# A change to a kernel

A Trainium2 kernel in Tile for eight cores. Each change is traced through the code before it is run; then its result is given, and at the end why.

## The inputs

From the reference program:

~~~python
kernel_name = 'mk_hybrid_d1_jaxref_r8_ecb210'
~~~

The reference program's inputs, by name, type and shape, before any split over the cores:

~~~text
L0_attn_a_x: bfloat16 [4, 1024, 128]
L0_attn_a_Wk: bfloat16 [128, 128]
L0_attn_a_Wq: bfloat16 [128, 128]
L0_attn_a_Wv: bfloat16 [128, 128]
L0_attn_a_Wo: bfloat16 [128, 128]
L0_attn_a_bo: bfloat16 [128]
L0_attn_a_kln_w: bfloat16 [8]
L0_attn_a_kln_b: bfloat16 [8]
L0_attn_a_qln_w: bfloat16 [8]
L0_attn_a_qln_b: bfloat16 [8]
L0_attn_b_ternary_factor_u: bfloat16 [1024, 128]
L0_attn_b_ternary_factor_v: bfloat16 [1024, 128]
L0_ffn_ln1_g: bfloat16 [128]
L0_ffn_ln1_b: bfloat16 [128]
L0_ffn_attn_w: bfloat16 [128, 128]
L0_ffn_ln2_g: bfloat16 [128]
L0_ffn_ln2_b: bfloat16 [128]
L0_ffn_gate_w: bfloat16 [8, 128]
L0_ffn_gate_proj: bfloat16 [8, 512, 128]
L0_ffn_up_proj: bfloat16 [8, 512, 128]
L0_ffn_down_proj: bfloat16 [8, 128, 512]
~~~

## The kernel

This version passes the check below. Parts that the changes do not touch are left out, as marked.

~~~python
from functools import partial as F_
from itertools import chain
import ml_dtypes
import numpy as np
import concourse.tile as tile
from concourse import bass, mybir
from concourse.kernels.custom_comms.operand import DstId, remote_transfer
from concourse.libnrt import (
    PhysicalAddress,
    get_dma_mask_from_physical,
    logical_to_physical_core_id,
)
F32 = mybir.dt.float32
BF = mybir.dt.bfloat16
HF = mybir.dt.float16
AF = mybir.ActivationFunctionType
ALU = mybir.AluOpType
AX = mybir.AxisListType
ET = mybir.EngineType
EPS = 1e-5
GROUPS = [list(range(8))]
SAFE = 75.0
def input_shard_spec():
    return {
        "L0_attn_a_x": (("core_a", "core_b"), None, None),
        "L0_attn_b_ternary_factor_u": ("hbm", None),
        "L0_attn_b_ternary_factor_v": ("hbm", None),
    }
# ... lines 29 to 46 left out
def kernel(tc, ins, outs):
    nc = tc.nc
    out = outs[0][:]
    W = {k[3:]: v[:] for k, v in ins.items()}
# ... lines 51 to 54 left out
    V, S, G, PE = nc.vector, nc.scalar, nc.gpsimd, nc.tensor
    from contextlib import ExitStack
    with ExitStack() as st:
        con = st.enter_context(tc.tile_pool(name="con", bufs=1))
        psF = st.enter_context(tc.tile_pool(name="psF", bufs=2, space=bass.MemoryType.PSUM))
        psV = st.enter_context(tc.tile_pool(name="psV", bufs=4, space=bass.MemoryType.PSUM))
        sm = st.enter_context(tc.tile_pool(name="sm", bufs=2))
        pd = st.enter_context(tc.tile_pool(name="pd", bufs=2, space=bass.MemoryType.DRAM))
        pstk = ExitStack()
        pf1 = pstk.enter_context(tc.tile_pool(name="pf", bufs=2))
        rst = ExitStack()
        raw = rst.enter_context(tc.tile_pool(name="raw", bufs=1))
        def vps(shape, dt=F32, nm="v"):
            return psV.tile(shape, dt, name=nm, tag="v")
        def fps(nm="f"):
            return psF.tile([128, 2, 512], F32, name=nm, tag="f")
        S.preload_act_table_set("natural_log_exp_and_others")
        xall = raw.tile([128, 8, 128], BF, name="xall")
        nc.sync.dma_start(out=xall[:, 0:4], in_=x[0, 0:512].rearrange("(n p) e -> p n e", p=128))
        nc.scalar.dma_start(out=xall[:, 4:8], in_=x[0, 512:1024].rearrange("(n p) e -> p n e", p=128))
        epst = con.tile([128, 1], F32, name="epst")
        mhalf = con.tile([128, 16], F32, name="mhalf")
        V.memset(epst[:], EPS)
        V.memset(mhalf[:], -0.5)
        einv = con.tile([128, 2], F32, name="einv")
        V.memset(einv[:], float(np.exp(-1.0)))
        LD = nc.sync.dma_start
        ident = con.tile([128, 128], BF, name="ident")
        LD(out=ident[:], in_=nc.inline_tensor(cst["ident"], name="c_ident")[:])
        identh = con.tile([128, 128], HF, name="identh")
        V.tensor_copy(out=identh[:], in_=ident[:])
        wqk = raw.tile([128, 2, 128], BF, name="wqk")
        LD(out=wqk[:, 1], in_=W["attn_a_Wk"])
        LD(out=wqk[:, 0], in_=W["attn_a_Wq"])
        hblk = raw.tile([128, 128], BF, name="hblk")
        LD(out=hblk[:], in_=nc.inline_tensor(cst["hblk"], name="c_hblk")[:])
        wv = raw.tile([128, 128], BF, name="wv")
        LD(out=wv[:], in_=W["attn_a_Wv"])
        hmask = raw.tile([128, 24], BF, name="hmask")
        LD(out=hmask[:], in_=nc.inline_tensor(cst["hmask"], name="c_hmask")[:])
        prm = raw.tile([128, 4, 8], BF, name="prm")
        for i, nm in enumerate(("qln_w", "qln_b", "kln_w", "kln_b")):
            LD(out=prm[:, i], in_=W["attn_a_" + nm].unsqueeze(0).broadcast_to([128, 8]))
        qkp = raw.tile([128, 4], F32, name="qkp")
        causal2 = raw.tile([128, 2, 64], BF, name="causal2")
        LD(out=causal2[:], in_=nc.inline_tensor(cst["causal"], name="c_causal")[:].rearrange("o p f -> p o f"))
        causal = raw.tile([128, 2, 32], BF, name="causal")
# ... lines 102 to 105 left out
        aw = raw.tile([128, 128], BF, name="aw")
        LD(out=aw[:], in_=W["ffn_attn_w"])
        gw = raw.tile([8, 128], BF, name="gw")
        LD(out=gw[:], in_=W["ffn_gate_w"])
        wgn = raw.tile([128, 32, 128], BF, name="wgn")
        wun = raw.tile([128, 32, 128], BF, name="wun")
        wdn = raw.tile([128, 8, 512], BF, name="wdn")
        lnp = con.tile([128, 4], BF, name="lnp")
        wo = raw.tile([128, 128], BF, name="wo")
        bo = raw.tile([128, 128], BF, name="bo")
        id32t = con.tile([128, 128], F32, name="id32t")
        xq = raw.tile([128, 2, 2, 128], BF, name="xq")
# ... lines 118 to 135 left out
        fun = con.tile([128, 4, 128], BF, name="fun")
        fvn = con.tile([128, 4, 128], BF, name="fvn")
        LD(out=fun[:], in_=fu.rearrange("(n p) e -> p n e", p=128))
        LD(out=fvn[:], in_=fv.rearrange("(n p) e -> p n e", p=128))
        lnp32 = con.tile([128, 4], F32, name="lnp32")
        xo = con.tile([128, 2, 2, 256], HF, name="xo")
        xr = [con.tile([128, 256], HF, name=f"xr{m}") for m in range(2)]
        gr = [con.tile([128, 256], HF, name=f"gr{m}") for m in range(2)]
        gs = [con.tile([128, 256], HF, name=f"gs{m}") for m in range(2)]
        orv = [con.tile([128, 8, 256], BF, name=f"orv{m}") for m in range(2)]
        omine = [con.tile([128, 256], BF, name=f"omine{m}") for m in range(2)]
        wgT = con.tile([128, 32, 128], HF, name="wgT")
        wuT = con.tile([128, 32, 128], HF, name="wuT")
        wdT = con.tile([128, 32, 128], HF, name="wdT")
        awT = con.tile([128, 128], HF, name="awT")
        gwT = con.tile([128, 8], F32, name="gwT")
        fuT = con.tile([128, 4, 128], HF, name="fuT")
        fvT = con.tile([128, 4, 128], HF, name="fvT")
        def prep_small():
            tp = vps([128, 1024], BF)
            PE.transpose(tp[:, 0:128], aw[:], ident[:])
            PE.transpose(tp[:, 128:136], gw[:], ident[0:8, 0:8])
            V.tensor_copy(out=awT[:], in_=tp[:, 0:128])
            V.tensor_copy(out=gwT[:], in_=tp[:, 128:136])
            V.tensor_copy(out=lnp32[:], in_=lnp[:])
            yield
        def prep_weights(lo, hi):
            wdnv = wdn[:].rearrange("h e (c i) -> h (e c) i", c=4)
            for o in range(lo, hi):
                for src, dst in ((wgn, wgT), (wun, wuT), (wdnv, wdT)):
                    tp = vps([128, 8, 128], BF)
                    for i in range(8):
                        PE.transpose(tp[:, i], src[:, 8 * o + i], ident[:])
                        if i == 3:
                            yield
                    V.tensor_copy(out=dst[:, 8 * o : 8 * o + 8], in_=tp[:])
                    yield
        def prep_b():
            tp = vps([128, 8, 128], BF)
            for i in range(4):
                PE.transpose(tp[:, i], fun[:, i], ident[:])
                PE.transpose(tp[:, 4 + i], fvn[:, i], ident[:])
                if i == 1:
                    yield
            V.tensor_copy(out=fuT[:], in_=tp[:, 0:4])
            V.tensor_copy(out=fvT[:], in_=tp[:, 4:8])
            yield
        def bn(xt, nb, nm):
            s6 = sm.tile([128, nb, 6], F32, name="s6" + nm)
            mv = sm.tile([128, nb, 2], F32, name="mv" + nm)
            for i in range(nb):
                V.bn_stats(out=s6[:, i], in_=xt[:, i])
            for i in range(nb):
                V.bn_aggr(out=mv[:, i], in_=s6[:, i])
            return mv
        x1 = con.tile([128, 4, 128], F32, name="x1")
        x2 = con.tile([128, 4, 128], F32, name="x2")
        A = {}
        SC = float(1.0 / np.sqrt(8.0))
        def attn_setup(pa):
            wm = sm.tile([128, 32], F32, name="wm")
# ... lines 197 to 199 left out
            A["wqkc"] = pa.tile([128, 2, 128], HF, name="wqkc")
# ... lines 201 to 205 left out
            pm = sm.tile([128, 4, 8], F32, name="pm")
# ... lines 207 to 210 left out
            A["wqm"] = sm.tile([128, 2, 16], F32, name="wqm")
# ... lines 212 to 215 left out
            A["kT"] = pa.tile([128, 1024], HF, name="kT")
            A["qm"] = pa.tile([128, 16, 2, 256], HF, name="qm")
            A["va"] = pa.tile([128, 8, 16, 9], BF, name="va")
            V.memset(A["va"][:, :, :, 8:9], 1.0)
            A["xb"] = pa.tile([128, 4, 128], F32, name="xb")
        def guard(pa):
            s2 = sm.tile([128, 4, 8], F32, name="g_s2")
            V.tensor_tensor(out=s2[:], in0=prm[:], in1=prm[:], op=ALU.mult)
            t = sm.tile([128, 4], F32, name="g_t")
# ... lines 225 to 231 left out
            A["flag"] = sm.tile([128, 1], mybir.dt.int32, name="flag")
            V.tensor_scalar(out=A["flag"][:], in0=t[:, 3:4], scalar1=0.0, scalar2=None, op0=ALU.is_equal)
            A["xs"] = pa.tile([128, 4, 128], F32, name="xs")
            G.memset(A["xs"][:], 0.0)
        def attn_true_max(pa):
            kT, qm, va = A["kT"], A["qm"], A["va"]
            mk = pa.tile([128, 2, 512], BF, name="mk_n")
# ... lines 239 to 242 left out
            ss = pa.tile([128, 1024], F32, name="ss")
            Ps = pa.tile([128, 1024], BF, name="Ps")
            PT = pa.tile([128, 8, 128], BF, name="PT")
            mx = pa.tile([128, 2], F32, name="mx")
            os_ = pa.tile([128, 128], HF, name="os")
            osT = pa.tile([128, 128], HF, name="osT")
# ... lines 249 to 286 left out
        def attn_pro(pa, m):
            xm = xall[:, 4 * m : 4 * m + 4]
            mv = bn(xm, 4, "0")
            rs = sm.tile([128, 4], F32, name="rs0")
# ... lines 291 to 295 left out
            xn = pa.tile([128, 4, 128], HF, name=f"xn{m}")
# ... lines 297 to 303 left out
            xnT = pa.tile([128, 512], HF, name=f"xnT{m}")
            V.tensor_copy(out=xnT[:], in_=tp[:].rearrange("p n e -> p (n e)"))
            yield
            if m == 0:
                kq = fps("kq")
                kk, kq_ = kq[:, 0], kq[:, 1, 0:256]
            else:
                kk, kq_ = vps([128, 512], F32, "kk")[:], vps([128, 256], F32, "kq_")[:]
            PE.matmul(kk, lhsT=A["wqkc"][:, 1], rhs=xnT[:], start=True, stop=True)
            PE.matmul(
# ... lines 314 to 320 left out
            sq = pa.tile([128, 768], HF, name=f"sq{m}")
            for lo, hi, src in parts:
                S.activation(sq[:, lo:hi], src, AF.Square, scale=0.25)
            yield
            lv = pa.tile([128, 768], F32, name=f"lv{m}")
            for lo, hi, _ in parts:
                vp = vps([128, hi - lo], F32, "vp")
                PE.matmul(vp[:], lhsT=hblk[:], rhs=sq[:, lo:hi], start=True, stop=True)
                S.activation(lv[:, lo:hi], vp[:], AF.Ln, bias=epst[:])
                S.activation(lv[:, lo:hi], lv[:, lo:hi], AF.Exp, scale=-0.5)
            yield
            A["fin", m] = (parts, lv, xnT)
            yield
        def attn_fin(pa, m):
            parts, lv, xnT = A["fin", m]
            z = pa.tile([128, 768], HF, name=f"z{m}")
            for lo, hi, src in parts:
                V.tensor_tensor(out=z[:, lo:hi], in0=src, in1=lv[:, lo:hi], op=ALU.mult)
            V.tensor_scalar(
                out=A["kT"][:, 512 * m : 512 * m + 512], in0=z[:, 0:512], scalar1=qkp[:, 2:3], scalar2=qkp[:, 3:4],
                op0=ALU.mult, op1=ALU.add,
            )
            for j in (10, 11, 12, 13, 14, 15, 0, 1, 2, 3, 4, 5, 6, 7, 8, 9):
                (G if j >= 10 else V).tensor_scalar(
                    out=A["qm"][:, j, m], in0=z[:, 512:768], scalar1=A["wqm"][:, 0, j : j + 1],
                    scalar2=A["wqm"][:, 1, j : j + 1], op0=ALU.mult, op1=ALU.add,
                )
                if j in (0, 3, 6):
                    yield
            yield
            vv = vps([128, 4, 128])
            for i in range(4):
                PE.matmul(vv[:, i], lhsT=xnT[:, 128 * i : 128 * i + 128], rhs=wv[:], start=True, stop=True)
# ... lines 354 to 357 left out
        def resid():
            for m in range(2):
                G.tensor_tensor(
                    out=A["xb"][:, 2 * m : 2 * m + 2], in0=xq[:, m],
                    in1=bo[:].unsqueeze(1).broadcast_to([128, 2, 128]), op=ALU.add,
                )
                G.tensor_tensor(
                    out=A["xb"][:, 2 * m : 2 * m + 2], in0=A["xb"][:, 2 * m : 2 * m + 2],
                    in1=A["xs"][:, 2 * m : 2 * m + 2], op=ALU.add,
                )
            yield
        def p_tile(pp, kd):
            P = pp.tile([128, 32, 128], BF, name="P")
            if kd > 0:
                G.memzero(P[:, :, 0 : 32 * kd])
            return P
        def attn_scores(pp, fill):
# ... lines 375 to 377 left out
            def do_av(m, bs, kb, Pv, hs):
                av = A["av", m, bs]
                A["left", m, bs] -= len(hs)
                for h in hs:
                    for i in range(len(bs)):
                        PE.matmul(
                            av[:, i, h, 0:9], lhsT=Pv[:, h, i], rhs=va[:, kb, h], start=(m, bs) not in started,
                            stop=(kb == 4 * m + 3), skip_group_check=True,
                        )
                        started.add((m, bs))
            slot = 0
            for m, bs in ((0, (0, 1)), (1, (0,)), (1, (1,))):
                nb, b0 = len(bs), bs[0]
                A["av", m, bs] = vps([128, nb, 16, 16], F32, "av")
                A["left", m, bs] = 16 * (4 * m + 4)
                for kb in range(4 * m + 4):
                    kd = kb - 4 * m
                    qlo = 32 * kd if kd > 0 else 0
                    n = 128 - qlo
                    if m == 0:
                        P = A["P0"][kb]
                    else:
                        if kb % 2 == 0:
                            P2 = pp.tile([128, 32, 128], BF, name="P")
                        P = P2[:, 16 * (kb % 2) : 16 * (kb % 2) + 16]
# ... lines 403 to 405 left out
                    for hp in range(16 // nh):
# ... lines 407 to 422 left out
                        slot += 1
                        for _ in range(max(nh * nb // 8, 2 if len(todo) > 4 else 1)):
                            if todo and todo[0][0] <= slot - (3 if kb < 7 else 1):
                                todo.pop(0)[1]()
                        fill(m, b0, kb, hp)
                    if kd >= 0:
# ... lines 429 to 434 left out
                    k = 8 // nb
                    todo += [(slot, F_(do_av, m, bs, kb, Pv, range(k * c, k * c + k))) for c in range(16 // k)]
            return todo
        def attn_tail(m, bs=(0, 1), x=0):
            nb = len(bs)
            n0 = 2 * m + bs[0]
            av = A["av", m, bs]
            rc = sm.tile([128, nb, 16], F32, name="rc")
            V.reciprocal(out=rc[:], in_=av[:, :, :, 8])
            o = sm.tile([128, nb, 128], HF, name="o")
# ... lines 445 to 449 left out
            yield
            tp = vps([128, nb, 128], HF)
            for i in range(nb):
                PE.transpose(tp[:, i], o[:, i], identh[:])
            oT = sm.tile([128, nb, 128], HF, name="oT")
            V.tensor_copy(out=oT[:], in_=tp[:])
            for _ in range(1 + x):
                yield
            po = vps([128, nb, 128])
            for i in range(nb):
                PE.matmul(po[:, i], lhsT=oT[:, i], rhs=wo[:], start=True, stop=True)
            V.tensor_tensor(out=x1[:, n0 : n0 + nb], in0=po[:], in1=A["xb"][:, n0 : n0 + nb], op=ALU.add)
            yield
        def rstd(out_, in_, n, act_rs):
            if act_rs:
                S.activation(out_, in_, AF.Ln)
                S.activation(out_, out_, AF.Exp, scale=-0.5)
            else:
                with tc.high_priority():
                    G.tensor_tensor(out=out_, in0=in_, in1=mhalf[:, 0:n], op=ALU.pow)
        def ffn_pro(pf, xf, R, i0=0, nb=2, act=False, w=3, x=0):
            if not R:
                R["acc"] = pf.tile([128, 2, 128], F32, name="acc")
                R["tT"] = pf.tile([128, 256], HF, name="tT")
                R["cw"] = sm.tile([128, 2, 8], F32, name="cw")
# ... lines 475 to 477 left out
            vv = sm.tile([128, 2, nb], F32, name="vv")
            V.tensor_scalar(out=vv[:, 0], in0=mv[:, :, 1], scalar1=EPS, scalar2=None, op0=ALU.add)
            V.tensor_scalar(
                out=vv[:, 1], in0=mv[:, :, 1], scalar1=1.0 + EPS, scalar2=EPS * EPS, op0=ALU.mult, op1=ALU.add
            )
            rr = sm.tile([128, 2, nb], F32, name="rr")
# ... lines 484 to 486 left out
            l1 = pf.tile([128, nb, 128], HF, name="l1")
# ... lines 488 to 492 left out
            for _ in range(1 + x):
                yield
            tp = vps([128, nb, 128], HF)
            for i in range(nb):
                PE.transpose(tp[:, i], l1[:, i], identh[:])
            nm = sm.tile([128, nb], F32, name="nm")
            V.tensor_tensor(out=nm[:], in0=mv[:, :, 0], in1=rr[:, 0], op=ALU.mult)
            l1T = pf.tile([128, nb, 128], HF, name="l1T")
            V.tensor_scalar(
                out=l1T[:], in0=tp[:], scalar1=lnp32[:, 0:1], scalar2=lnp32[:, 1:2], op0=ALU.mult, op1=ALU.add
            )
            for _ in range(1 + x):
                yield
            hp = vps([128, nb, 128])
            for i in range(nb):
                PE.matmul(hp[:, i], lhsT=l1T[:, i], rhs=awT[:], start=True, stop=True)
            h = pf.tile([128, nb, 128], F32, name="h")
            for i in range(nb):
                V.scalar_tensor_tensor(
                    out=h[:, i], in0=xt[:, i], scalar=rr[:, 0, i : i + 1], in1=hp[:, i], op0=ALU.mult, op1=ALU.add
                )
            mv2 = bn(h, nb, "g")
            r2 = sm.tile([128, nb], F32, name="r2")
            V.tensor_scalar(out=r2[:], in0=mv2[:, :, 1], scalar1=EPS, scalar2=None, op0=ALU.add)
            rstd(r2[:], r2[:], nb, False)
            for _ in range(w):
                yield
            t0 = pf.tile([128, nb, 128], F32, name="t0")
            for i in range(nb):
# ... lines 522 to 524 left out
                )
            G.tensor_tensor(out=acc, in0=h[:], in1=xt, op=ALU.add)
            for i in range(nb):
                G.tensor_scalar(out=acc[:, i], in0=acc[:, i], scalar1=nm[:, i : i + 1], scalar2=None, op0=ALU.subtract)
            for _ in range(1 + x):
                yield
            tq = vps([128, nb, 128])
            for i in range(nb):
                PE.transpose(tq[:, i], t0[:, i], id32t[:])
            tqf = tq[:].rearrange("p n e -> p (n e)")
            tT32 = pf.tile([128, 128 * nb], F32, name="tT32")
            V.tensor_scalar(out=tT, in0=tqf, scalar1=lnp32[:, 2:3], scalar2=lnp32[:, 3:4], op0=ALU.mult, op1=ALU.add)
            S.activation(tT32[:], tqf, AF.Identity, bias=lnp32[:, 3:4], scale=lnp32[:, 2:3])
            R["n"] = R.get("n", 0) + nb
            yield
            yield
            lp = vps([128, nb, 8])
            for i in range(nb):
                PE.matmul(lp[:, i], lhsT=tT32[:, 128 * i : 128 * i + 128], rhs=gwT[:], start=True, stop=True)
            lg = sm.tile([128, nb, 8], F32, name="lg")
            V.tensor_copy(out=lg[:], in_=lp[:])
            top = sm.tile([128, nb, 8], F32, name="top")
            for i in range(nb):
                V.max(out=top[:, i], in_=lg[:, i])
            mk = sm.tile([128, nb, 8], F32, name="mk")
            V.tensor_tensor(out=mk[:], in0=lg[:], in1=top[:, :, 1:2].broadcast_to([128, nb, 8]), op=ALU.is_ge)
            if act:
                s12 = sm.tile([128, nb, 1], F32, name="s12")
                V.tensor_tensor(out=s12[:], in0=top[:, :, 0:1], in1=top[:, :, 1:2], op=ALU.add)
                V.scalar_tensor_tensor(
                    out=cw, in0=lg[:], scalar=2.0, in1=s12[:].broadcast_to([128, nb, 8]),
# ... lines 556 to 558 left out
                yield
                V.tensor_scalar(out=cw, in0=cw, scalar1=0.5, scalar2=0.5, op0=ALU.mult, op1=ALU.add)
                V.tensor_tensor(out=cw, in0=cw, in1=mk[:], op=ALU.mult)
            else:
                d = sm.tile([128, nb, 1], F32, name="d")
                V.tensor_tensor(out=d[:], in0=top[:, :, 0:1], in1=top[:, :, 1:2], op=ALU.subtract)
                p = sm.tile([128, nb, 1], F32, name="p")
# ... lines 566 to 568 left out
                c = sm.tile([128, 3, nb], F32, name="c")
                pv = p[:].rearrange("p n o -> p (n o)")
                V.tensor_scalar(out=c[:, 0], in0=pv, scalar1=1.0, scalar2=None, op0=ALU.add)
                V.reciprocal(out=c[:, 0], in_=c[:, 0])
                V.tensor_tensor(out=c[:, 1], in0=c[:, 0], in1=pv, op=ALU.mult)
                V.tensor_tensor(out=c[:, 2], in0=c[:, 0], in1=c[:, 1], op=ALU.subtract)
                for i in range(nb):
                    V.tensor_scalar(
                        out=cw[:, i], in0=lg[:, i], scalar1=top[:, i, 0:1], scalar2=c[:, 2, i : i + 1],
                        op0=ALU.is_ge, op1=ALU.mult,
                    )
                for i in range(nb):
                    V.scalar_tensor_tensor(
                        out=cw[:, i], in0=cw[:, i], scalar=c[:, 1, i : i + 1], in1=mk[:, i], op0=ALU.add, op1=ALU.mult
                    )
            yield
        def ffn_both(pf, R, xouts, need, done):
            items = [(m, e) for m in range(2) for e in range(8)]
            st_g, st_a = {}, {}
            def gate(m, e):
                if e == 0:
                    need(m)
                gp = fps("g")
                gv = gp[:].rearrange("p a f -> p (a f)").rearrange("p (c n) -> p c n", n=256)
                for c in range(4):
                    PE.matmul(gv[:, c], lhsT=wgT[:, 4 * e + c], rhs=R[m]["tT"][:], start=True, stop=True)
                sg = st_g[m, e] = pf.tile([128, 4, 256], HF, name="sg", bufs=3)
                S.activation(sg[:], gv, AF.Silu)
            def up_(m, e):
                act = st_a[m, e] = pf.tile([128, 4, 256], HF, name="act", bufs=3)
                for c0 in (0, 2):
                    up = vps([128, 2, 256])
                    for c in range(2):
                        PE.matmul(up[:, c], lhsT=wuT[:, 4 * e + c0 + c], rhs=R[m]["tT"][:], start=True, stop=True)
                    V.tensor_tensor(out=act[:, c0 : c0 + 2], in0=up[:], in1=st_g[m, e][:, c0 : c0 + 2], op=ALU.mult)
            def down(m, e):
                act, cw, acc = st_a[m, e], R[m]["cw"], R[m]["acc"]
                op = vps([128, 2, 128], F32, "op")
                for i in range(2):
                    for c in range(4):
                        PE.matmul(
                            op[:, i], lhsT=act[:, c, 128 * i : 128 * i + 128], rhs=wdT[:, 4 * e + c],
                            start=(c == 0), stop=(c == 3), skip_group_check=True,
                        )
                if e >= 6:
                    for i in range(2):
                        V.scalar_tensor_tensor(
                            out=xouts[m][:, i] if e == 7 else acc[:, i], in0=op[:, i], scalar=cw[:, i, e : e + 1],
                            in1=acc[:, i], op0=ALU.mult, op1=ALU.add,
                        )
                    if e == 7:
                        done(m)
                else:
                    oe = pf.tile([128, 2, 128], F32, name="oe", bufs=3)
                    for i in range(2):
                        S.mul(oe[:, i], op[:, i], cw[:, i, e : e + 1])
                    G.tensor_tensor(out=acc[:], in0=acc[:], in1=oe[:], op=ALU.add)
            gate(*items[0])
            yield
            for k, it in enumerate(items):
                if k + 1 < len(items):
                    gate(*items[k + 1])
                yield
                up_(*it)
                yield
                if k:
                    down(*items[k - 1])
                yield
            down(*items[-1])
            yield
        def mix(main, *others):
            for _ in main:
                for o in others:
                    next(o, None)
            for o in others:
                for _ in o:
                    pass
        def spread(g, n):
            for _ in g:
                for _ in range(n):
                    yield
        def wait_(n, g):
            for _ in range(n):
                yield
            yield from g
        def mix2(main, *others):
            for _ in main:
                for o in others:
                    next(o, None)
        def run(g):
            for _ in g:
                pass
        def b_pro(cc, xt, m):
            xm = xt[:, 2 * m : 2 * m + 2]
            mv = bn(xm, 2, "b")
            rb = sm.tile([128, 2], F32, name="rb")
            V.tensor_scalar(out=rb[:], in0=mv[:, :, 1], scalar1=EPS, scalar2=None, op0=ALU.add)
            with tc.high_priority():
                G.tensor_tensor(out=rb[:], in0=rb[:], in1=mhalf[:, 0:2], op=ALU.pow)
            yield
            xn = sm.tile([128, 2, 128], HF, name="xnb")
            for i in range(2):
                V.tensor_scalar(
                    out=xn[:, i], in0=xm[:, i], scalar1=mv[:, i, 0:1], scalar2=rb[:, i : i + 1],
                    op0=ALU.subtract, op1=ALU.mult,
                )
            yield
            tp = vps([128, 2, 128], HF)
            for i in range(2):
                PE.transpose(tp[:, i], xn[:, i], identh[:])
            V.tensor_copy(out=xo[:, m, 0], in_=tp[:].rearrange("p n e -> p (n e)"))
            send(cc, m, xr[m], xo[:, m, 0])
            yield
        Gsb = con.tile([128, 8, 128], F32, name="Gsb")
        def attn_b(pb, pb2, pq, cc, xt):
            xf = xo[:].rearrange("p m a f -> p (m a f)")
            live = {}
            def prep_a(cp, nm, lo, hi):
                if lo == 0:
                    live[nm, cp] = pb2.tile([128, 1024], HF, name=nm)
                wt = fuT if nm == "uT" else fvT
                ps = vps([128, hi - lo])
                PE.matmul(ps[:], lhsT=wt[:, cp], rhs=xf[:, lo:hi], start=True, stop=True)
                dst = live[nm, cp][:, lo:hi]
                if nm == "vT":
                    S.copy(dst, ps[:])
                else:
                    V.tensor_copy(out=dst, in_=ps[:])
            def prep_v(cp):
                vT = live["vT", cp]
                v1 = pb.tile([128, 8, 128], HF, name="v1")
                tp = vps([128, 8, 128], HF)
                vst = vT[:].rearrange("p (J i t) -> p J t i", J=4, t=2)
                for J in range(4):
                    for t in range(2):
                        PE.transpose(tp[:, 2 * J + t], vst[:, J, t], identh[:])
                V.tensor_copy(out=v1[:], in_=tp[:])
                vr = pb2.tile([128, 4, 8, 128], HF, name="vr")
                live["vr", cp] = vr
                vd = pd.tile([128, 1024], HF, name="vd")
                nc.sync.dma_start(out=vd[:], in_=v1[:].rearrange("p a f -> p (a f)"))
                for g in range(4):
                    nc.sync.dma_start(
                        out=vr[32 * g : 32 * g + 32].rearrange("p J a f -> p J (a f)"),
                        in_=vd[:].rearrange("(J p) f -> p J f", J=4),
                    )
            def prep_u(cp):
                uT = live["uT", cp]
                ut = pb2.tile([128, 8, 128], HF, name="ut")
                live["ut", cp] = ut
                tp = vps([128, 8, 128], HF)
                for i in range(8):
                    PE.transpose(tp[:, i], uT[:, 128 * i : 128 * i + 128], identh[:])
                V.tensor_copy(out=ut[:], in_=tp[:])
            def f_mm(cp, sb, th):
                if ("qt", cp) not in live:
                    live["qt", cp] = pb2.tile([128, 2, 8, 2, 512], HF, name="qt")
                qh = live["qh", cp, sb, th] = pq.tile([128, 2, 512], HF, name="qh")
                uT, vT = live["uT", cp], live["vT", cp]
                fp = fps("F")
                for ci in range(2):
                    PE.matmul(
                        fp[:, ci], lhsT=uT[64 * ci : 64 * ci + 64, 128 * sb : 128 * sb + 128],
                        rhs=vT[64 * ci : 64 * ci + 64, 512 * th : 512 * th + 512], start=True, stop=True,
                        skip_group_check=True,
                    )
                S.activation(qh[:], fp[:], AF.Sigmoid, scale=2.0**-10)
            def f_tr(cp, sb, th):
                V.transpose(
                    out=live["qt", cp][:, th, sb].rearrange("p c f -> p (c f)").bitcast(F32),
                    in_=live["qh", cp, sb, th][:].rearrange("p c f -> p (c f)").bitcast(F32),
                )
            def v2_step(cp, th, s0, s1):
                if s0 == 0:
                    live["v2", cp] = vps([128, 512], F32, "v2")
                v2, ut = live["v2", cp], live["ut", cp]
                for sb in range(s0, s1):
                    for ci in range(2):
                        PE.matmul(
                            v2[64 * ci : 64 * ci + 64, :], lhsT=ut[:, sb, 64 * ci : 64 * ci + 64],
                            rhs=live["qh", cp, sb, th][:, ci], start=(sb == 0), stop=(sb == 7), skip_group_check=True,
                        )
                if s1 < 8:
                    return
                if ("v2s", cp) not in live:
                    live["v2s", cp] = pb2.tile([128, 2, 512], HF, name="v2s")
                V.tensor_scalar(
                    out=live["v2s", cp][:, th], in0=v2[:], scalar1=2.0**-10, scalar2=None, op0=ALU.mult
                )
            def v1_step(cp, q):
                if q == 0:
                    live["v1p", cp] = [vps([128, 256], F32, f"v1p{g}") for g in range(4)]
                v1p, vr = live["v1p", cp], live["vr", cp]
                qtv = live["qt", cp][:].rearrange("p h s c (J k t) -> p c h J t s k", J=8, t=2)
                for Jr in range(2 * q, 2 * q + 2):
                    J = Jr
                    JB, Jq = J // 4, J % 4
                    for t in range(2):
                        for ci in range(2):
                            for g in range(4):
                                PE.matmul(
                                    v1p[g][64 * ci : 64 * ci + 64].rearrange("p (s k) -> p s k", k=32),
                                    lhsT=vr[32 * g : 32 * g + 32, Jq, 2 * JB + t, 64 * ci : 64 * ci + 64],
                                    rhs=qtv[32 * g : 32 * g + 32, ci, J // 8, J % 8, t],
                                    start=(Jr == 0 and t == 0), stop=(Jr == 15 and t == 1), skip_group_check=True,
                                )
                if q == 7:
                    v1s = pb.tile([128, 8, 4, 32], HF, name="v1s")
                    live["v1s", cp] = v1s
                    for g in range(4):
                        dst = v1s[:, :, g]
                        src = v1p[g][:].rearrange("p (s k) -> p s k", k=32)
                        V.tensor_scalar(out=dst, in0=src, scalar1=2.0**-10, scalar2=None, op0=ALU.mult)
            OWN, PEER = (0, 1, 4, 5), (2, 3, 6, 7)
            def proj(cp, blocks, dst, add=None):
                v1s, v2s = live["v1s", cp], live["v2s", cp]
                nb_ = len(blocks)
                gp = vps([128, nb_, 128])
                for i, tb in enumerate(blocks):
                    o = 128 * (tb % 4)
                    PE.matmul(
                        gp[:, i], lhsT=v2s[:, tb // 4, o : o + 128], rhs=fvn[:, cp],
                        start=(i == 0), stop=False, skip_group_check=True,
                    )
                for i, tb in enumerate(blocks):
                    PE.matmul(
                        gp[:, i], lhsT=v1s[:, tb].rearrange("p g k -> p (g k)"), rhs=fun[:, cp],
                        start=False, stop=True, skip_group_check=True,
                    )
                if add is None:
                    V.tensor_copy(out=dst, in_=gp[:])
                else:
                    V.tensor_tensor(out=dst, in0=gp[:], in1=add, op=ALU.add)
            def proj_all(cp, own):
                d = Gsb[:, 0:4] if own else Gsb[:, 4:8]
                proj(cp, OWN if own else PEER, d, (xt[:] if own else None) if cp == 0 else d)
            def proj_last(m):
                sl = slice(4 + 2 * m, 6 + 2 * m)
                proj(3, PEER[2 * m : 2 * m + 2], gs[m][:].rearrange("p (n e) -> p n e", n=2), Gsb[:, sl])
                send(cc, 2 + m, gr[m], gs[m][:])
                d = Gsb[:, 2 * m : 2 * m + 2]
                proj(3, OWN[2 * m : 2 * m + 2], d, d)
            pend = []
            def steps(*ss):
                for t_ in ss:
                    f_mm(*t_)
                    pend.append(F_(f_tr, *t_))
            with tc.manual_schedule(engines={ET.PE, ET.DVE}):
                bp = b_pro(cc, xt, 1)
                V.tensor_copy(out=xo[:, 0, 1], in_=xr[0][:])
                prep_a(0, "vT", 0, 512)
                prep_a(0, "uT", 0, 512)
                next(bp)
                steps((0, 0, 0), (0, 1, 0))
                next(bp)
                steps((0, 2, 0))
                run(bp)
                pend.pop(0)()
                steps((0, 3, 0))
                pend.pop(0)()
                prep_a(0, "uT", 512, 768)
                steps((0, 4, 0), (0, 5, 0))
                while len(pend) > 1:
                    pend.pop(0)()
                prep_a(0, "vT", 512, 768)
                V.tensor_copy(out=xo[:, 1, 1], in_=xr[1][:])
                prep_a(0, "uT", 768, 1024)
                prep_a(0, "vT", 768, 1024)
                steps((0, 6, 0), (0, 7, 0))
                prep_u(0)
                while len(pend) > 1:
                    pend.pop(0)()
                prep_v(0)
                for cp in range(4):
                    pv, nx = cp - 1, cp + 1
                    P = [[] for _ in range(8)]
                    if cp:
                        v1 = [F_(v1_step, pv, q) for q in range(8)]
                        P[0] += v1[0:3]
                        P[1] += v1[3:6]
                        P[2] += v1[6:8]
                        P[3] += [F_(v2_step, pv, 1, 0, 4)]
                        P[4] += [F_(v2_step, pv, 1, 4, 8)]
                        P[5 if cp == 3 else 6] += [F_(proj_all, pv, False), F_(proj_all, pv, True)]
                    if cp < 3:
                        P[3 if cp else 4] += [F_(prep_a, nx, "vT", 0, 512)]
                        P[4] += [F_(prep_a, nx, "vT", 512, 1024)]
                        P[5] += [F_(prep_a, nx, "uT", 0, 512), F_(prep_a, nx, "uT", 512, 1024), F_(prep_v, nx)]
                        P[6] += [F_(prep_u, nx)]
                        P[7] += [F_(v2_step, cp, 0, 0, 8)]
                    else:
                        P[6] += [F_(v2_step, 3, 0, 0, 8)]
                        P[7] += [F_(v1_step, 3, q) for q in range(4)]
                    for bu in range(0 if cp else 4, 8):
                        steps((cp, (2 * bu) % 8, bu // 4), (cp, (2 * bu) % 8 + 1, bu // 4))
                        for f in P[bu]:
                            f()
                            if len(pend) > 1:
                                pend.pop(0)()
                        while len(pend) > 1:
                            pend.pop(0)()
                for f in pend:
                    f()
                for q in range(4, 8):
                    v1_step(3, q)
                proj_last(0)
                v2_step(3, 1, 0, 8)
                proj_last(1)
        def send(cc, slot, dst, src):
            for arm in tc.SwitchCoreId([ET.Pool], n=512):
                node = arm.node_id_4
# ... lines 880 to 895 left out
        def finish(cc, m, xm):
            V.tensor_copy(out=omine[m][:], in_=xm.rearrange("p n e -> p (n e)"))
            cc.remote_dma_broadcast_einops(orv[m][:], omine[m][:], remote_sem=cc.sems[4 + m], repeat="R p f -> S p R f")
        def store(cc, m):
            cc.wait_inc(cc.sems[4 + m], 16, acquire=[orv[m][:]])
            nc.sync.dma_start(
                out=ov[m], in_=orv[m][:].rearrange("q (t p) f -> q t (p f)", p=2)
            )
        shared = [t[:] for t in xr + gr + orv]
        with tc.collective(replica_groups=GROUPS, shared_outs=shared, sems=6) as cc:
            pf = pf1
            R = [{}, {}]
            pa = rst.enter_context(tc.tile_pool(name="pa", bufs=1))
            pp = rst.enter_context(tc.tile_pool(name="pp", bufs=4))
# ... lines 910 to 915 left out
            with tc.If(unsafe > 0):
                run(attn_fin(pa, 0))
                run(attn_fin(pa, 1))
                attn_true_max(pa)
            with tc.manual_schedule(engines={ET.PE, ET.DVE, ET.Pool}):
                pw = chain(prep_weights(0, 4), prep_b())
                next(pw)
                run(attn_fin(pa, 0))
                next(pw)
                fin1 = attn_fin(pa, 1)
                fp0 = chain(resid(), attn_tail(0), ffn_pro(pf, x1[:, 0:2], R[0]))
                fp1 = chain(attn_tail(1, (0,)), ffn_pro(pf, x1[:, 2:4], R[1], 0, 1))
                def fill(m, b, kb, hp):
                    if m == 0 and kb > 0:
                        next(fin1, None)
                    if m == 1:
                        if b == 0 and kb == 0 and hp == 0:
                            run(fin1)
                            run(prep_small())
                        if kb < 4 and b == 0 or hp == 0 and kb < 6:
                            next(pw, None)
                        if A["left", 0, (0, 1)] == 0:
                            next(fp0, None)
                        if A["left", 1, (0,)] == 0:
                            next(fp1, None)
                todo = attn_scores(pp, fill)
                run(fp0)
                ch = chain(attn_tail(1, (1,), 1), ffn_pro(pf, x1[:, 2:4], R[1], 1, 1, True, 4, 1))
                bq = []
                def need(m):
                    while m and R[1].get("n", 0) < 2:
                        next(fp1, None)
                        next(ch, None)
                def done(m):
                    if m == 0:
                        bq.append(spread(b_pro(cc, x2, 0), 3))
                mo = ffn_both(pf, R, [x2[:, 0:2], x2[:, 2:4]], need, done)
                for k, _ in enumerate(mo):
                    if k == 0:
                        for _, f in todo:
                            f()
                    next(fp1, None)
                    next(ch, None)
                    if k >= 2 and k % 3 != 1:
                        next(pw, None)
                    if bq:
                        next(bq[0], None)
                run(bq[0])
            rst.close()
            pstk.close()
            with tc.tile_pool(name="pb", bufs=1) as pb, tc.tile_pool(name="pb2", bufs=2) as pb2, tc.tile_pool(name="pq", bufs=16) as pq:
                attn_b(pb, pb2, pq, cc, x2)
            with tc.tile_pool(name="pf2", bufs=2) as pf:
                R = [{}, {}]
                x3, x4 = x1, x2
                dm = pf.tile([128, 1], F32, name="dm")
                S.activation(dm[:], epst[:], AF.Silu)
                def x3_(m):
                    V.tensor_tensor(
                        out=x3[:, 2 * m : 2 * m + 2], in0=gr[m][:].rearrange("p (n e) -> p n e", n=2),
                        in1=Gsb[:, 2 * m : 2 * m + 2], op=ALU.add,
                    )
                    yield
                with tc.manual_schedule(engines={ET.PE, ET.DVE, ET.Pool}):
                    chs = [
                        chain(x3_(m), ffn_pro(pf, x3[:, 2 * m : 2 * m + 2], R[m], 0, 2, True, 3 + m, m))
                        for m in range(2)
                    ]
                    def need(m):
                        k = 0
                        while R[m].get("n", 0) < 2:
                            next(chs[m])
                            if m == 0 and k in (7, 8):
                                next(chs[1])
                            k += 1
                    def done(m):
                        finish(cc, m, x4[:, 2 * m : 2 * m + 2])
                    for _ in ffn_both(pf, R, [x4[:, 0:2], x4[:, 2:4]], need, done):
                        next(chs[0], None)
                        next(chs[1], None)
# ... lines 996 to 998 left out
~~~

## The check

Each version is built for the chip and then run in the instruction-level simulator with its race detector on. The run must end, and the outputs must be finite and agree with the reference within bounds. A version can fail by a data race, a semaphore race, a deadlock, NaN or inf, wrong values, a read of memory that it has not written, or a refusal by the build. The simulator fills memory that was never written with NaN and refuses most reads of bytes that still belong to an earlier tile. Tile gives a tile its slot at its first write; tiles of one tag take their slots in the order in which the code first writes them, while other ready work may be reordered; a deadlock over slots is found when the kernel is built.

## Change 1, to the kernel above

~~~diff
--- before.py
+++ after.py
@@ -582,7 +582,7 @@
                         out=cw[:, i], in0=cw[:, i], scalar=c[:, 1, i : i + 1], in1=mk[:, i], op0=ALU.add, op1=ALU.mult
                     )
             yield
-        def ffn_both(pf, R, xouts, need, done):
+        def ffn_both(pf, R, xouts, need, done, last=lambda sg: None):
             items = [(m, e) for m in range(2) for e in range(8)]
             st_g, st_a = {}, {}
             def gate(m, e):
@@ -594,6 +594,8 @@
                     PE.matmul(gv[:, c], lhsT=wgT[:, 4 * e + c], rhs=R[m]["tT"][:], start=True, stop=True)
                 sg = st_g[m, e] = pf.tile([128, 4, 256], HF, name="sg", bufs=3)
                 S.activation(sg[:], gv, AF.Silu)
+                if (m, e) == (1, 7):
+                    last(sg)
             def up_(m, e):
                 act = st_a[m, e] = pf.tile([128, 4, 256], HF, name="act", bufs=3)
                 for c0 in (0, 2):
@@ -712,14 +714,14 @@
                         out=vr[32 * g : 32 * g + 32].rearrange("p J a f -> p J (a f)"),
                         in_=vd[:].rearrange("(J p) f -> p J f", J=4),
                     )
-            def prep_u(cp):
+            def prep_u(cp, lo=0, hi=8):
                 uT = live["uT", cp]
-                ut = pb2.tile([128, 8, 128], HF, name="ut")
-                live["ut", cp] = ut
-                tp = vps([128, 8, 128], HF)
-                for i in range(8):
-                    PE.transpose(tp[:, i], uT[:, 128 * i : 128 * i + 128], identh[:])
-                V.tensor_copy(out=ut[:], in_=tp[:])
+                if lo == 0:
+                    live["ut", cp] = pb2.tile([128, 8, 128], HF, name="ut")
+                tp = vps([128, hi - lo, 128], HF)
+                for i in range(lo, hi):
+                    PE.transpose(tp[:, i - lo], uT[:, 128 * i : 128 * i + 128], identh[:])
+                V.tensor_copy(out=live["ut", cp][:, lo:hi], in_=tp[:])
             def f_mm(cp, sb, th):
                 if ("qt", cp) not in live:
                     live["qt", cp] = pb2.tile([128, 2, 8, 2, 512], HF, name="qt")
@@ -809,53 +811,77 @@
                 d = Gsb[:, 2 * m : 2 * m + 2]
                 proj(3, OWN[2 * m : 2 * m + 2], d, d)
             pend = []
+            fdone = set()
             def steps(*ss):
                 for t_ in ss:
+                    if t_ in fdone:
+                        continue
+                    fdone.add(t_)
                     f_mm(*t_)
                     pend.append(F_(f_tr, *t_))
             with tc.manual_schedule(engines={ET.PE, ET.DVE}):
                 bp = b_pro(cc, xt, 1)
-                V.tensor_copy(out=xo[:, 0, 1], in_=xr[0][:])
+                def pops(n):
+                    while len(pend) > n:
+                        pend.pop(0)()
                 prep_a(0, "vT", 0, 512)
                 prep_a(0, "uT", 0, 512)
                 next(bp)
-                steps((0, 0, 0), (0, 1, 0))
+                steps((0, 0, 0))
+                prep_a(1, "vT", 0, 512)
                 next(bp)
+                steps((0, 1, 0))
+                prep_a(1, "uT", 0, 512)
+                pops(1)
+                run(bp)
                 steps((0, 2, 0))
-                run(bp)
-                pend.pop(0)()
+                pops(1)
+                prep_a(0, "uT", 512, 768)
                 steps((0, 3, 0))
-                pend.pop(0)()
-                prep_a(0, "uT", 512, 768)
-                steps((0, 4, 0), (0, 5, 0))
-                while len(pend) > 1:
-                    pend.pop(0)()
-                prep_a(0, "vT", 512, 768)
+                prep_u(0, 0, 4)
+                pops(1)
+                steps((0, 4, 0))
+                pops(1)
+                steps((0, 5, 0))
+                v2_step(0, 0, 0, 4)
                 V.tensor_copy(out=xo[:, 1, 1], in_=xr[1][:])
+                pops(1)
                 prep_a(0, "uT", 768, 1024)
-                prep_a(0, "vT", 768, 1024)
-                steps((0, 6, 0), (0, 7, 0))
-                prep_u(0)
-                while len(pend) > 1:
-                    pend.pop(0)()
+                prep_a(0, "vT", 512, 1024)
+                steps((1, 0, 0))
+                pops(1)
+                steps((0, 6, 0))
+                prep_u(0, 4, 8)
                 prep_v(0)
+                pops(1)
+                steps((0, 7, 0))
+                pops(1)
+                steps((1, 1, 0))
+                v2_step(0, 0, 4, 8)
+                pops(1)
+                steps((1, 2, 0))
+                pops(1)
+                steps((1, 3, 0))
+                pops(1)
                 for cp in range(4):
                     pv, nx = cp - 1, cp + 1
                     P = [[] for _ in range(8)]
                     if cp:
                         v1 = [F_(v1_step, pv, q) for q in range(8)]
-                        P[0] += v1[0:3]
-                        P[1] += v1[3:6]
-                        P[2] += v1[6:8]
+                        P[0] += v1[4:6] if cp == 1 else v1[0:3]
+                        P[1] += v1[6:8] if cp == 1 else v1[3:6]
+                        P[2] += [] if cp == 1 else v1[6:8]
                         P[3] += [F_(v2_step, pv, 1, 0, 4)]
                         P[4] += [F_(v2_step, pv, 1, 4, 8)]
                         P[5 if cp == 3 else 6] += [F_(proj_all, pv, False), F_(proj_all, pv, True)]
                     if cp < 3:
-                        P[3 if cp else 4] += [F_(prep_a, nx, "vT", 0, 512)]
+                        if cp:
+                            P[3] += [F_(prep_a, nx, "vT", 0, 512)]
                         P[4] += [F_(prep_a, nx, "vT", 512, 1024)]
-                        P[5] += [F_(prep_a, nx, "uT", 0, 512), F_(prep_a, nx, "uT", 512, 1024), F_(prep_v, nx)]
+                        P[5] += [F_(prep_a, nx, "uT", 0, 512)] if cp else []
+                        P[5] += [F_(prep_a, nx, "uT", 512, 1024), F_(prep_v, nx)]
                         P[6] += [F_(prep_u, nx)]
-                        P[7] += [F_(v2_step, cp, 0, 0, 8)]
+                        P[7] += [F_(v2_step, cp, 0, 0, 8)] if cp else [F_(v1_step, 0, q) for q in range(4)]
                     else:
                         P[6] += [F_(v2_step, 3, 0, 0, 8)]
                         P[7] += [F_(v1_step, 3, q) for q in range(4)]
@@ -949,8 +975,13 @@
                 def done(m):
                     if m == 0:
                         bq.append(spread(b_pro(cc, x2, 0), 3))
-                mo = ffn_both(pf, R, [x2[:, 0:2], x2[:, 2:4]], need, done)
+                def last(sg):
+                    dm = pf.tile([128, 1], F32, name="dm")
+                    S.activation(dm[:], sg[:, 0, 0:1], AF.Sigmoid)
+                mo = ffn_both(pf, R, [x2[:, 0:2], x2[:, 2:4]], need, done, last)
                 for k, _ in enumerate(mo):
+                    if k == 42:
+                        V.tensor_copy(out=xo[:, 0, 1], in_=xr[0][:])
                     if k == 0:
                         for _, f in todo:
                             f()
~~~

### Trace

1. The hunks in order.
 - `ffn_both` gains `last`, a callback defaulting to a no-op; `gate` calls it with `sg` at (1, 7).
 - `prep_u` takes `lo, hi`; it touches `ut` (pb2), a psV tile of tag "v", and `uT` columns 128·lo to 128·hi.
 - `steps` gains the set `fdone`, skipping any tuple already issued; it touches `pend`, `qh`, `qt` and psF.
 - The `attn_b` prologue is reordered: cp 1 halves of `vT`/`uT`, early `v2_step`, and (1,0..3,0) are issued there; the `xo[:, 0, 1]` copy is removed.
 - In the cp loop, for cp 0 `P[7]` becomes `v1_step(0, 0..3)`; for cp 1 `P[0]` and `P[1]` become `v1[4:6]` and `v1[6:8]`, and `P[2]` gets no `v1`.
 - The first FFN phase defines `last` (tile `dm` in `pf`, a Sigmoid on ScalarE) and copies `xr[0]` to `xo[:, 0, 1]` at `k == 42`.

2. `last`: `S.activation(dm[:], sg[:, 0, 0:1], AF.Sigmoid)` reads `sg` just written by the Silu in the same `gate`. The input is [128, 1] fp16 in SBUF and the output [128, 1] fp32 in SBUF, which ScalarE may do. `pf` is `pf1` at that point, since the later `with ... as pf` has not yet run. The second `ffn_both` call uses the default. `dm` grows `pf` by a few dozen bytes per partition; the total cannot be formed from the printed lines.

3. Does `k == 42` occur, and does the copy follow the send? `ffn_both` yields once, then 3 × 16, then once: k runs 0 to 49. `down(0, 7)` runs before the yield at k = 27, so `bq` fills there. `spread(..., 3)` runs the `b_pro` parts at k = 27, 30 and 33, and the third part holds `send(cc, m, xr[m], xo[:, m, 0])`. The copy at k = 42 is therefore traced nine trips after the send. The wait inside `send` is in left-out lines; the removed copy also relied only on that.

4. `xf` columns: m0/a0 is 0:256, m0/a1 is 256:512, m1/a0 is 512:768, m1/a1 is 768:1024. `prep_a(0, ., 0, 512)` needs both m0 parts, written at k = 33 and k = 42. `prep_a(0, "uT", 512, 768)` comes after `run(bp)`, which writes `xo[:, 1, 0]`. `prep_a(0, "uT", 768, 1024)` and `prep_a(0, "vT", 512, 1024)` come after `V.tensor_copy(out=xo[:, 1, 1], in_=xr[1][:])`. A 512-column fp32 output is one 2 KiB bank. The operands all have writers.

5. `prep_u(0, 0, 4)` reads `uT` columns 0:512, written; `prep_u(0, 4, 8)` reads 512:1024, written by the two preceding quarter calls. `v2_step(0, 0, 0, 4)` needs `ut[:, 0:4]` and `qh` for sb 0..3, all issued earlier; `v2_step(0, 0, 4, 8)` follows `steps((0, 7, 0))` and `prep_u(0, 4, 8)`.

6. Can psV starve? From `v2_step(0,0,0,4)` until `(0,0,4,8)` one of four slots is held, leaving three for `prep_a`, `prep_u` and `prep_v`, each evacuated right away. Later, `v1_step(0, 0)` takes four slots in cp 0 bu 7 and holds them until q = 7 in cp 1 bu 1. Between these, `f_mm` would use psF only, and no `vps` is called. The `proj` and `v2_step` calls come at bu 3 or later, so no wait cycle forms.

7. `qh`, 16 slots: the prologue issues 8 + 4 = 12, cp 0 bu 4..7 adds 8. The eight (0, ., 0) tiles have been read by both `f_tr` and `v2_step` in the prologue, so 12 are live; cp 1 bu 2 and 3 bring 16, and `v2_step(0, 1, 0, 4)` at bu 3 frees slots before bu 4 wants two more. No fault arises in the slots.

8. Are the transposes issued before `v1_step` reads `qt`? `f_tr(cp, sb, th)` alone writes `live["qt", cp][:, th, sb]`. `v1_step` reads `qtv[32 * g : 32 * g + 32, ci, J // 8, J % 8, t]`, leaving `s` and `k` whole, so every call reads all eight sb of its th. For q = 0..3, J is 0..7 and th is 0; for q = 4..7, J is 8..15 and th is 1.
 At the end of the prologue `pops(1)` leaves `pend` = [f_tr(1,3,0)]. It is FIFO, so all eight f_tr(0, sb, 0) are out, and `v1_step(0, 0..3)` in cp 0 bu 7 is covered.

9. The queue by hand for th = 1. In cp 0, bu 4 appends (0,0,1), (0,1,1) and drains to one; bu 5 and 6 do likewise. At bu 7 the queue starts as [(0,5,1)] and grows to [(0,5,1), (0,6,1), (0,7,1)]. After the first `v1_step`, `if len(pend) > 1` pops (0,5,1); after the second, (0,6,1); after the third and fourth, length is 1 and nothing is popped. The closing `while len(pend) > 1` does nothing. The queue leaves cp 0 as [f_tr(0,7,1)].

10. cp 1, bu 0: `steps((1, 0, 0), (1, 1, 0))`. Both tuples entered `fdone` in the prologue, so `continue` is taken and `pend` stays at one. `P[0]` then calls `v1_step(0, 4)`, which reads `qt` of cp 0 at th 1, sb 0..7, with f_tr(0,7,1) still unissued. The pop guard is false after it, and again after `v1_step(0, 5)`.
 bu 1: `steps((1, 2, 0), (1, 3, 0))` is skipped as well, and `v1_step(0, 6)` and `(0, 7)` read the same block. Only bu 2 appends (1,4,0), (1,5,0) and finally pops f_tr(0,7,1), after q = 7 has already evacuated `v1p`.
 Before the change, bu 0 appended two fresh entries and ran `v1[0:3]` (th 0), so f_tr(0,7,1) was out before q = 4.

11. Could something else have filled `qt[:, 1, 7]` for cp 0? It is the first `qt` tile of pb2, in space where earlier pools closed; no other line writes that block. A dependency tracker sees a read followed by a later write, so it would order the write after the read rather than rescue it. PE and DVE are both under `manual_schedule`, so on each of them the traced order stands. Every core runs this path.

12. Forecast: the deciding fault is `v1_step(0, 4..7)` reading `qt` for (cp 0, th 1, sb 7) before its only writer `f_tr(0, 7, 1)` is issued. It is certain on every schedule, since `pend` is Python order. The bytes are either unwritten NaN or left from an earlier tile, so the read itself should be refused or flagged first. NaN in the outputs would be only its consequence. The other hunks close.

Verdict before the run: it reads memory that it has not written, or goes out of bounds (chance of passing: 3 in 100).

### Result

The version read memory that it had not written, or went out of bounds.

~~~text
concourse.bass_interp.WorkerFailure: Worker process crashed during simulation: 1 (exit code 1), 2 (exit code 1), 3 (exit code 1), 4 (exit code 1), 7 (exit code 1), 8 (exit code 1)
Worker 1 raised RuntimeError: Attempt to read data for sbuf tensor qt_2824 (id: 227) accessed memory that's potentially conflicting with
- wun_159 (line 111, id: 23)
(The other workers' errors are in this exception's `raised`, and on stderr.)
~~~

## Trying a fix

Step 10 found it. The refused tile qt_2824 (id: 227) is cp 0's `qt`, whose th 1, sb 7 block is unwritten. Those bytes still belong to wun_159 (id: 23), allocated at line 111. The repair must issue f_tr(0, 7, 1) before `v1[4:6]`; cp 1's `P[0]` is where.

~~~diff
--- before.py
+++ after.py
@@ -869,5 +869,5 @@
                     if cp:
                         v1 = [F_(v1_step, pv, q) for q in range(8)]
-                        P[0] += v1[4:6] if cp == 1 else v1[0:3]
+                        P[0] += [F_(pops, 0)] + v1[4:6] if cp == 1 else v1[0:3]
                         P[1] += v1[6:8] if cp == 1 else v1[3:6]
                         P[2] += [] if cp == 1 else v1[6:8]
~~~

`pops(0)` empties `pend`, so all eight th 1 transposes of cp 0 precede `v1_step(0, 4)`. It adds no tile. Live `qh` tiles still peak at 16 of 16, at cp 1 bu 3, before `v2_step(0, 1, 0, 4)` frees four, and psV keeps its four `v1p` slots. Later pairs keep the old lag of one. A second fault in the early `xr[0]` copy or the left-out lines could still show, which is the main risk. Chance of passing: 88 in 100.

The patched version passed the check.

The run confirms that with `pops(0)` ahead of `v1[4:6]` no read is refused; the patched version was not run on a chip. The patch cures the fault: it places the writer before its reader and keeps the rest of change 1. It gives up holding back one pending `f_tr` past cp 1's first two steps, bu 0 and 1. Draining `pend` fully after cp 0's bu 7 would serve as well. The `xr[0]` copy passed too, though no run tested it alone.

## Why change 1 failed

The stated check decides the case: most reads of bytes that still belong to an earlier tile are refused, and this one was. The message does not name the reading instruction; by the code it is likely the matmul in `v1_step(0, 4)`. A chip would be harmed too (not run): the printed order makes TensorE multiply old weight bytes into the v1 term. Before the change, two fresh `steps` entries pushed the last transpose out while `v1[0:3]` read th 0 only.

The trace in hindsight. Steps 8, 9 and 10 decided it, and they hold. Recounted, the queue contents, the 50 trips of `ffn_both`, the copy at k = 42 and the 16 `qh` slots agree with the code.

Step 11's point that the block lay in space of closed pools is confirmed by the message, and step 12's choice of a refused read over NaN is settled. Step 3 rested on the left-out lines of `send`. The patched version keeps that copy at k = 42, which clears it in the simulator only. The trace named no second fault, and the patched version showed none.

To carry over. When a change makes a helper skip work already issued, and a deferred queue drains only down to one entry, list what is left in the queue at each skipped call and check it against the next reader of the bytes that entry writes.
